# Moving the x transposes of tiles 6 to 10 from SA bank 1 to the Y bank, with the PE waits that go with the move

A Trainium2 kernel in raw Bass, reviewed for correctness before it was run.

## The reference

~~~python
import numpy as np
import jax
import jax.numpy as jnp
def _softmax(x, axis=-1):
    return jax.nn.softmax(x, axis=axis)
def _gelu(x):
    return jax.nn.gelu(x, approximate=True)
def _silu(x):
    return jax.nn.silu(x)
def _sigmoid(x):
    return jax.nn.sigmoid(x)
def _layernorm(x, axis=-1, eps=1e-05):
    m = jnp.mean(x, axis=axis, keepdims=True)
    v = jnp.var(x, axis=axis, keepdims=True)
    return (x - m) / jnp.sqrt(v + eps)
def _scatter_add(tgt, idx, src, axis=0):
    return tgt.at[idx].add(src)
def _segment_sum(src, seg, n):
    return jax.ops.segment_sum(src, seg, n)
kernel_name = 'mk_cond_resid_d1_seqx_r2_f433bc'
def setup_inputs(seed: int=0):
    np.random.seed(seed)
    _w = jnp.asarray
    def _rec_inputs():
        import jax
        import jax.numpy as jnp
        _rk = jax.random.key(seed)
        x = 7.22e-05 + 1 * jax.random.normal(jax.random.fold_in(_rk, 1), (16, 512, 512), jnp.float32)
        _lenS = 512 - jax.random.randint(jax.random.fold_in(_rk, 7), (16,), 0, max(1, 512 // 4) + 1, jnp.int32)
        _lenS2 = 512 - jax.random.randint(jax.random.fold_in(_rk, 8), (16,), 0, max(1, 512 // 4) + 1, jnp.int32)
        cond_1024 = 0.00782532 + 1.00527 * jax.random.normal(jax.random.fold_in(_rk, 11), (16, 512), jnp.float32)
        return (x, cond_1024)
    x, cond_1024 = _rec_inputs()
    def _L0_cond_setup():
        import jax, jax.numpy as jnp
        import numpy as np
        EPS = 1e-06
        HEADS = 16
        def _layernorm(x, weight=None):
            mu = jnp.mean(x, axis=-1, keepdims=True)
            var = jnp.var(x, axis=-1, keepdims=True)
            y = (x - mu) / jnp.sqrt(var + EPS)
            return y if weight is None else y * weight
        def _apply_rope(x, position):
            e = x.shape[-1]
            t = x.shape[-2]
            x_rope, x_pass = (x[..., :e // 2], x[..., e // 2:])
            xr = x_rope.reshape(*x_rope.shape[:-1], -1, 2)
            pos = position[:t].reshape(1, 1, t, -1, 2)
            cos, sin = (pos[..., 0], pos[..., 1])
            x0, x1 = (xr[..., 0], xr[..., 1])
            rot = jnp.stack([x0 * cos - x1 * sin, x1 * cos + x0 * sin], axis=-1)
            rot = rot.reshape(*rot.shape[:-2], -1)
            return jnp.concatenate([rot.astype(x.dtype), x_pass], axis=-1)
        key = jax.random.key(seed)
        ks = jax.random.split(key, 8)
        B, T, D, TD = (8, 512, 512, 512)
        e = D // HEADS
        s = 0.02
        return {'x': jax.random.normal(ks[0], (B, T, D), jnp.float32), 'time': jax.random.normal(ks[1], (B, 1, TD), jnp.float32), 'position': jax.random.normal(ks[2], (T, e // 4, 2), jnp.float32), 'mod_w': jax.random.normal(ks[3], (TD, 3 * D), jnp.float32) * s, 'mod_b': jax.random.normal(ks[4], (3 * D,), jnp.float32) * s, 'w_qkv': jax.random.normal(ks[5], (D, 3 * D), jnp.float32) * s, 'w_out': jax.random.normal(ks[6], (D, D), jnp.float32) * s, 'q_norm_w': jnp.ones((e,), jnp.float32), 'k_norm_w': jnp.ones((e,), jnp.float32)}
    _L0_cond_all = _L0_cond_setup()
    _L0_cond_in = {k: v for k, v in _L0_cond_all.items() if k in ('position', 'mod_w', 'mod_b', 'w_qkv', 'w_out', 'q_norm_w', 'k_norm_w')}
    del _L0_cond_all
    return {'x': x, 'cond_1024': cond_1024, 'L0_cond_position': _L0_cond_in['position'], 'L0_cond_mod_w': _L0_cond_in['mod_w'], 'L0_cond_mod_b': _L0_cond_in['mod_b'], 'L0_cond_w_qkv': _L0_cond_in['w_qkv'], 'L0_cond_w_out': _L0_cond_in['w_out'], 'L0_cond_q_norm_w': _L0_cond_in['q_norm_w'], 'L0_cond_k_norm_w': _L0_cond_in['k_norm_w']}
def reference(x, cond_1024, L0_cond_position, L0_cond_mod_w, L0_cond_mod_b, L0_cond_w_qkv, L0_cond_w_out, L0_cond_q_norm_w, L0_cond_k_norm_w):
    import jax
    import jax.numpy as jnp
    def _L0_cond_ref(x, time, position, mod_w, mod_b, w_qkv, w_out, q_norm_w, k_norm_w):
        import jax, jax.numpy as jnp
        import numpy as np
        EPS = 1e-06
        HEADS = 16
        def _layernorm(x, weight=None):
            mu = jnp.mean(x, axis=-1, keepdims=True)
            var = jnp.var(x, axis=-1, keepdims=True)
            y = (x - mu) / jnp.sqrt(var + EPS)
            return y if weight is None else y * weight
        def _apply_rope(x, position):
            e = x.shape[-1]
            t = x.shape[-2]
            x_rope, x_pass = (x[..., :e // 2], x[..., e // 2:])
            xr = x_rope.reshape(*x_rope.shape[:-1], -1, 2)
            pos = position[:t].reshape(1, 1, t, -1, 2)
            cos, sin = (pos[..., 0], pos[..., 1])
            x0, x1 = (xr[..., 0], xr[..., 1])
            rot = jnp.stack([x0 * cos - x1 * sin, x1 * cos + x0 * sin], axis=-1)
            rot = rot.reshape(*rot.shape[:-2], -1)
            return jnp.concatenate([rot.astype(x.dtype), x_pass], axis=-1)
        B, T, D = x.shape
        H = HEADS
        e = D // H
        h = _layernorm(x)
        mod = jax.nn.silu(time) @ mod_w + mod_b
        shift, scale, gate = jnp.split(mod, 3, axis=-1)
        h = h * (scale + 1.0) + shift
        qkv = (h @ w_qkv).reshape(B, T, 3, H, e).transpose(2, 0, 3, 1, 4)
        q, k, v = (qkv[0], qkv[1], qkv[2])
        q = _apply_rope(_layernorm(q, q_norm_w), position)
        k = _apply_rope(_layernorm(k, k_norm_w), position)
        scores = jnp.einsum('bhqe,bhke->bhqk', q, k) / jnp.sqrt(jnp.asarray(e, q.dtype))
        attn = jax.nn.softmax(scores, axis=-1)
        o = jnp.einsum('bhqk,bhke->bhqe', attn, v)
        o = o.transpose(0, 2, 1, 3).reshape(B, T, D)
        return o @ w_out * gate
    x = x + _L0_cond_ref(x, cond_1024[:, None, :], L0_cond_position, L0_cond_mod_w, L0_cond_mod_b, L0_cond_w_qkv, L0_cond_w_out, L0_cond_q_norm_w, L0_cond_k_norm_w)
    return x
_drawn_inputs = setup_inputs
def setup_inputs(seed=0):
    import zlib
    import numpy as np
    out = dict(_drawn_inputs(seed))
    spreads = {'L0_cond_q_norm_w': (1.0, 0.6), 'L0_cond_k_norm_w': (1.0, 0.6)}
    factors = {'cond_1024': 2.747,
     'L0_cond_position': 4.199,
     'L0_cond_mod_w': 2.69,
     'L0_cond_mod_b': 8.0,
     'L0_cond_w_qkv': 2.695,
     'L0_cond_w_out': 2.688}
    for name, (base, spread) in spreads.items():
        noise = np.random.default_rng([zlib.crc32(name.encode()), seed]).standard_normal(out[name].shape)
        drawn = base * np.exp(spread * noise) if base else spread * noise
        out[name] = jnp.asarray(drawn.astype(out[name].dtype))
    for name, factor in factors.items():
        out[name] = (out[name] * factor).astype(out[name].dtype)
    return out
~~~

## The kernel before

This version passed the check below.

Parts that the change does not touch are left out, as marked.

~~~python
from contextlib import ExitStack
import concourse.bass as bass
from concourse import mybir
ALU = mybir.AluOpType
ACT = mybir.ActivationFunctionType
AX = mybir.AxisListType
F32 = mybir.dt.float32
F32R = mybir.dt.float32r
P = 128
NEWTON = 4
FIRST_TILES = ((0, 1), (1, 4), (4, 6))
FT = 6
def cond_attention_kernel(nc, x, cond, position, mod_w, mod_b, w_qkv, w_out, q_norm_w, k_norm_w, out):
    NB, T, D = x.shape
    E = q_norm_w.shape[0]
    H = D // E
    TT = T // P
    DT = D // P
    HG = P // E
    NG = H // HG
    R = E // 2
    PAIRS = R // 2
    EPS = 1e-6
    SCALE = float(E) ** -0.5
    NT = NB * TT
    NS = NB * NG
    assert TT == 4 and DT == 4 and HG == 4 and NG == 4 and NT == NS
    LAST = NS - 1
    mod_rows = nc.dram_tensor("mod_rows", (NB, 3 * D), F32, kind="Internal").ap()
    x_t = x.rearrange("b (t p) d -> b t p d", p=P)
    out_t = out.rearrange("b (t p) d -> b t p d", p=P)
    def tile(n):
        return 0 <= n < NT
    def group(g):
# ... lines 35 to 47 left out
    with ExitStack() as ctx:
        def sb(name, shape, dt=F32):
            return ctx.enter_context(nc.sbuf_tensor(name, shape, dt))
        def sem(name):
            return ctx.enter_context(nc.semaphore(name))
# ... lines 53 to 91 left out
        SA = ctx.enter_context(nc.psum_tensor("SA", [P, 2, 512], F32))
        SM = ctx.enter_context(nc.psum_tensor("SM", [P, 2, 512], F32))
        MB = ctx.enter_context(nc.psum_tensor("MB", [P, 2, 512], F32))
        O = ctx.enter_context(nc.psum_tensor("O", [P, 512], F32))
        Y = ctx.enter_context(nc.psum_tensor("Y", [P, 512], F32))
# ... lines 97 to 112 left out
        siluT_done, mod_partial, mod_first, mod_product = (
            sem("siluT_done"), sem("mod_partial"), sem("mod_first"), sem("mod_product"))
        h_hi, squared, raw_out, v_out, o_out, qk_high = (
            sem("h_hi"), sem("squared"), sem("raw_out"), sem("v_out"), sem("o_out"), sem("qk_high"))
        cT_out, s_exp, sum_ln, sum_ready = sem("cT_out"), sem("s_exp"), sem("sum_ln"), sem("sum_ready")
        root_ln, root_guess = sem("root_ln"), sem("root_guess")
        first_ln = [sem("first_ln0"), sem("first_ln1"), sem("first_ln2")]
# ... lines 120 to 122 left out
        x_stats, ss_done, newton_step, x_norm, qk_norm = (
            sem("x_stats"), sem("ss_done"), sem("newton_step"), sem("x_norm"), sem("qk_norm"))
        x_scaled, h_lo, qk_low, max_out, o_scaled, y_gated = (
            sem("x_scaled"), sem("h_lo"), sem("qk_low"), sem("max_out"), sem("o_scaled"), sem("y_gated"))
        keys_summed, pass_set = sem("keys_summed"), sem("pass_set")
        o_high, o_low, last_high, last_low, wout_low = (
# ... lines 129 to 141 left out
        modw_rows = rows[:, 1].rearrange("p t j n -> p (t j n)").rearrange("p (j c n) -> p j c n", j=2, c=DT)
        modw_raw = [modw_rows[:, 0], modw_rows[:, 1],
                    probs[:, 2]]
        bias_rows = [vals[:, 0, 0, :], vals[:, 0, 1, :], sum_inv[:]]
        oT_rows = oT[:].rearrange("p a b n -> p a (b n)")
        cond_sb = oT_rows[0:NB, 0, :]
        silu_sb = squares[0:NB, :]
        siluT = gate[:, 0:DT * E].rearrange("p (c b) -> p c b", c=DT)
        parts_sb = oT_rows[:, 1:4, :]
        mod_sb = oT_rows[0:NB, 1:4, :]
        sel_first = gated[:, P:2 * P]
        sel = gated[:, 2 * P:2 * P + NB]
        wout_raw = probs[:, 3]
        w_mean = gated[:, 0:DT * 2 * H].rearrange("p (j c h) -> p j c h", j=2, c=DT)
        pos_sb = xres[:, 0:TT * R].rearrange("p (t c) -> p t c", t=TT)
        norm_w = xres[:, TT * R:TT * R + 2 * E].rearrange("p (j e) -> p j e", j=2)
        first_x = [xin[:, 0, :], xin[:, 1, :], vals[:, 0, 2, :], vals[:, 0, 3, :]]
        last_gated = [rows[:, 0, t, 0, :] for t in range(TT)]
        last_res = [shift_scale[:, 0, :], shift_scale[:, 1, :], rows[:, 0, 2, 1, :], rows[:, 0, 3, 1, :]]
        last_hi = [hT_hi[:, i].rearrange("p c t -> p (c t)") for i in range(2)] + [qk_hi[:, 0, j, :] for j in range(2)]
        last_lo = [hT_lo[:, i].rearrange("p c t -> p (c t)") for i in range(2)] + [qk_lo[:, 0, j, :] for j in range(2)]
        last_banks = [MB[:, 1, :], Y[:], SM[:, 1, :], SA[:, 0, :]]
        def x_rows(n):
            return first_x[n] if n < TT else xin[:, n % 2, :]
        def x_buffers(n):
            if n < 2:
                return tuple(a[:, 1, n, :].rearrange("p (c t) -> p c t", c=DT) for a in (qk_hi, qk_lo))
            return hT_hi[:, n % 2], hT_lo[:, n % 2]
        def group_out(g):
            return oT[:, :, g % NG, :] if (g // NG) % 2 else oT[:, g % NG, :, :]
        def tile_out(n):
            return oT[:, n % TT, :, :] if (n // TT) % 2 else oT[:, :, n % TT, :]
        def key_probs(g, t):
            if homes[g][t] == TT:
                return rows[:, 0, 0:2].rearrange("p t j n -> p (t j) n")
            return probs[:, homes[g][t]]
        def head_rows(i):
            return slice(E * i, E * (i + 1))
        def qm_bank(i):
            return SM[:, i, :] if i < 2 else MB[:, i - 2, :]
        def s_bank(i):
            return SA[:, i, :] if i < 2 else SM[:, i - 2, :]
        block = ctx.enter_context(nc.Block())
        @block.sync
        def _(sp):
            sp.dma_start(cond_sb, cond).then_inc(ld_cond, 16)
            sp.dma_start(pos_sb, position.rearrange("(t p) i c -> p t (i c)", p=P)).then_inc(ld_tables, 16)
            for j, w in enumerate((q_norm_w, k_norm_w)):
                sp.dma_start(norm_w[:, j, :], w.rearrange("(a e) -> a e", a=1).to_broadcast([P, E])
# ... lines 191 to 200 left out
            def load_first(n):
                sp.dma_start(x_rows(n), x_t[0, n]).then_inc(ld_first[n], 16)
            load_modulation(1)
            load_modulation(0)
# ... lines 205 to 219 left out
            def load_x(n):
                sp.wait_ge(xT_done, n - 3 if n < TT + 2 else n - 1)
                sp.dma_start(xin[:, n % 2, :], x_t[n // TT, n % TT]).then_inc(ld_x[n % 2], 16)
            def load_gate(b):
# ... lines 224 to 230 left out
            def load_residual(n):
                if n == 0:
                    sp.wait_ge(tables_ready, 1)
                else:
                    sp.wait_ge(st_y, 16 * n)
                sp.dma_start(xres[:], x_t[n // TT, n % TT]).then_inc(ld_res, 16)
# ... lines 237 to 251 left out
            for s in range(LAST + 1):
                if tile(s + 8):
                    load_x(s + 8)
                if s - 4 >= 0 and (s - 4) % TT == 0:
                    load_gate((s - 4) // TT)
                if s == LAST:
                    sp.wait_ge(qkT_done, 2 * (NS - NG))
                    for t in range(TT):
                        sp.dma_start(last_res[t], x_t[NB - 1, t]).then_inc(ld_last[t], 16)
                if s - 5 >= 0:
                    store(s - 5)
                if s - 4 >= 0:
                    load_residual(s - 4)
                if tile(s + 8) and (s + 8) % TT == 0:
                    load_shift_scale((s + 8) // TT)
            load_gate(NB - 1)
            store(NT - 5)
            for t in range(TT):
                sp.wait_ge(last_added[t], 1)
                sp.dma_start(out_t[NB - 1, t], last_res[t]).then_inc(st_y, 16)
            sp.wait_ge(st_y, 16 * NT)
        @block.tensor
        def _(pe):
            def transpose_x(n):
                pe.wait_ge(x_norm, n + 1)
                if n > 0:
                    pe.wait_ge(h_hi, n)
                    pe.wait_ge(h_lo, n)
                if n - 6 >= 0:
                    pe.wait_ge(s_exp, 2 * (TT * (n - 6) + 1) + 2)
                for k in range(DT):
                    mm = pe.transpose(SA[:, 1, k * P:(k + 1) * P], x_rows(n)[:, k * P:(k + 1) * P], ident[:])
                mm.then_inc(xT_done, 1)
            def begin_projection(n, j, bank, count):
                x_hi, _ = x_buffers(n)
                cols = slice(j * D, (j + 1) * D)
                pe.wait_ge(h_hi, n + 1)
                for k in range(count):
                    pe.matmul(bank, x_hi[:, k, :], wqkv_hi[:, k, cols], start=(k == 0), stop=False)
            def project(n, j, bank, begun=0):
                x_hi, x_lo = x_buffers(n)
                cols = slice(j * D, (j + 1) * D)
                pe.wait_ge(h_hi, n + 1)
                if n < 2:
                    pe.wait_ge(w_high[j], 1)
                for k in range(begun, DT):
                    pe.matmul(bank, x_hi[:, k, :], wqkv_hi[:, k, cols], start=(k == 0), stop=False)
                pe.wait_ge(h_lo, n + 1)
                for k in range(DT):
                    pe.matmul(bank, x_lo[:, k, :], wqkv_hi[:, k, cols], start=False, stop=False)
                if n < 2:
                    pe.wait_ge(w_low[j], 1)
                for k in range(DT):
                    mm = pe.matmul(bank, x_hi[:, k, :], wqkv_lo[:, k, cols], start=False, stop=(k == DT - 1))
                mm.then_inc((q_done, k_done, v_done)[j], 1)
            def project_out(n, bank, first, last):
                for m in range(first, last):
                    g, (o, w) = m // 3, ((o_hi, wout_hi), (o_hi, wout_lo), (o_lo, wout_hi))[m % 3]
                    mm = pe.matmul(bank, o[:, g, :], w[:, g, :], start=(m == 0), stop=(m == 11))
                if last == 12:
                    mm.then_inc(y_done, 1)
            def project_last(t, first, last):
                bank = last_banks[t]
                for g in range(first, last):
                    for i, (o, w) in enumerate(((last_hi, wout_hi), (last_hi, wout_lo), (last_lo, wout_hi))):
                        mm = pe.matmul(bank, o[g][:, t * P:(t + 1) * P], w[:, g, :],
                                       start=(g == 0 and i == 0), stop=(g == NG - 1 and i == 2))
                if last == NG:
                    mm.then_inc(y_done, 1)
            def transpose_qk(g, j):
                b, i = g // NG, g % NG
                if i == 0:
                    pe.wait_ge(rope_step, 6 * (TT * b + 3) + 3 * (j + 1))
                if g == 0:
                    pe.wait_ge(v_out, TT)
                elif j == 0:
                    pe.wait_ge(max_out, 2 * TT * g)
                for t in range(TT):
                    mm = pe.transpose(MB[:, j, t * P:(t + 1) * P], rows[:, b % 2, t, j, i * P:(i + 1) * P], ident[:])
                mm.then_inc(qkT_done, 1)
            def scores_by_query(g, t):
                n = TT * g + t
# ... lines 334 to 339 left out
                if g > 0:
                    pe.wait_ge(s_exp, 2 * (n - TT) + 1)
                cols = slice(t * P, (t + 1) * P)
                for i in range(HG):
                    r = head_rows(i)
                    mm = pe.matmul(qm_bank(i), qk_hi[r, g % 2, 0, cols], qk_hi[r, g % 2, 1, :], start=True, stop=True)
                mm.then_inc(qm_done, 1)
            def scores_by_query_half(g, t, half):
                n = TT * g + t
                if t == 0 and half == 0:
                    pe.wait_ge(qk_low, 2 * g + 2)
                pe.wait_ge(max_out, 2 * n + half)
                cols = slice(t * P, (t + 1) * P)
                for i in range(2):
                    r = head_rows(2 * half + i)
                    mm = pe.matmul(MB[:, i, :], qk_hi[r, g % 2, 0, cols], qk_hi[r, g % 2, 1, :], start=True, stop=True)
                mm.then_inc(qm_half, 1)
            def transpose_c(g):
                pe.wait_ge(max_out, 2 * TT * (g + 1))
                if g > 0:
                    pe.wait_ge(s_exp, 2 * TT * g)
                else:
                    pe.wait_ge(raw_out, raw_count(5, 1))
                for t in range(TT):
                    mm = pe.transpose(SA[:, 0, t * P:(t + 1) * P].bitcast(F32R), cst[:, t, :], ident_r[:])
                mm.then_inc(cT_done, 1)
            def scores_by_key(g, t):
                n = TT * g + t
                if t == 0:
                    pe.wait_ge(cT_out, g + 1)
                    if g == 0:
                        pe.wait_ge(h_hi, 6)
                        pe.wait_ge(h_lo, 6)
                if n > 0:
                    pe.wait_ge(s_exp, 2 * n)
                if t == 0 or (group(g + 1) and not late(g + 1)):
                    pe.wait_ge(max_out, 2 * (n + TT - 1) + 1)
                if t == 2 and tile(g + 6):
                    pe.wait_ge(h_hi, g + 7)
                    pe.wait_ge(h_lo, g + 7)
                cols = slice(t * P, (t + 1) * P)
                ring = g % 2
                for a, c in ((qk_hi, qk_hi), (qk_hi, qk_lo), (qk_lo, qk_hi)):
                    for i in range(HG):
                        r = head_rows(i)
                        pe.matmul(s_bank(i), a[r, ring, 1, cols], c[r, ring, 0, :],
                                  start=(a is qk_hi and c is qk_hi), stop=False)
                for i in range(HG):
                    r = head_rows(i)
                    mm = pe.matmul(s_bank(i), ones_r[r, :], cT[r, :], start=False, stop=True)
                mm.then_inc(s_done, 1)
            def weigh_values(g, t):
                n = TT * g + t
                b = g // NG
                pe.wait_ge(s_exp, 2 * n + 2)
                pe.wait_ge(v_out, TT * b + t + 1)
                if t == 0:
                    if g > 0:
                        pe.wait_ge(o_out, g)
                    else:
                        pe.wait_ge(gate_out, 1)
                for i in range(HG):
                    h = HG * (g % NG) + i
                    mm = pe.matmul(O[head_rows(i), :], vals[:, b % 2, t, E * h:E * (h + 1)],
                                   key_probs(g, t)[:, i, :],
                                   start=(t == 0), stop=(t == TT - 1), skip_group_check=True)
                mm.then_inc(pv_step, 1)
            def add_over_keys(g):
                if late(g):
                    pe.wait_ge(first_added, 16 * (g + 1))
                    pe.wait_ge(second_added, 16 * (g + 1))
                else:
                    pe.wait_ge(keys_summed, g + 1)
                parts = (0, 2) if late(g) else (2,)
                for t in parts:
                    for i in range(HG):
                        mm = pe.matmul(Y[head_rows(i), :], ones_r[:, 0:E].bitcast(F32),
                                       key_probs(g, t)[:, i, :],
                                       start=(t == parts[0]), stop=(t == 2), skip_group_check=True)
                mm.then_inc(ones_done, 1)
            def add_last_sums(t):
                for i in range(HG):
                    mm = pe.matmul(MB[head_rows(i), 0, :], ones_r[:, 0:E].bitcast(F32),
                                   key_probs(LAST, t)[:, i, :],
                                   start=(t == 0), stop=(t == 3), skip_group_check=True)
                if t == 3:
                    mm.then_inc(ones_done, 1)
            pe.wait_ge(consts, 5)
            pe.wait_ge(silu_ready, 1)
            for c in range(DT):
                mm = pe.transpose(SA[:, 0, c * NB:(c + 1) * NB], silu_sb[:, c * P:(c + 1) * P], ident[0:NB, 0:NB])
            mm.then_inc(siluT_done, 1)
            def modulation_parts(j, bank):
                pe.wait_ge(ld_mod[j], 16)
                for c in range(DT):
                    mm = pe.matmul(bank[head_rows(c), :], siluT[:, c, :], modw_raw[j][:, c, :],
                                   start=True, stop=True, skip_group_check=True)
                mm.then_inc(mod_partial, 1)
            pe.wait_ge(siluT_ready, 1)
            modulation_parts(1, SM[:, 1, :])
# ... lines 440 to 455 left out
            project(1, 1, MB[:, 0, :])
            pe.wait_ge(v_out, 1)
            project(2, 0, MB[:, 1, :])
            transpose_x(3)
# ... lines 460 to 472 left out
            modulation_parts(2, O[:])
            pe.wait_ge(v_out, 2)
            project(4, 0, Y[:])
            transpose_x(5)
# ... lines 477 to 492 left out
            for s in range(LAST + 1):
# ... lines 494 to 498 left out
                if s > 0:
                    weigh_values(s - 1, 3)
                if s > 0 and tile(s + 4):
                    if s > 1:
                        pe.wait_ge(sum_ln, s - 1)
                    if tile(s + 5):
                        pe.wait_ge(raw_out, raw_count(s + 5, 1))
                    begin_projection(s + 4, 2, Y[:], 2)
                if late(s + 1):
                    scores_by_query_half(s + 1, 0, 0)
                elif group(s + 1):
                    scores_by_query(s + 1, 0)
                if s > 0 and tile(s + 4):
                    project(s + 4, 2, Y[:], 2)
                if late(s + 1):
# ... lines 514 to 518 left out
                if s == LAST:
                    add_last_sums(0)
                n = s - 5 if s < LAST else NT - TT - 1
                if n >= 0:
                    pe.wait_ge(o_high, n + 1)
                    pe.wait_ge(sum_ln, s - 1)
                    if tile(s + 4):
                        pe.wait_ge(v_out, s + 5)
                    if n == 0:
                        pe.wait_ge(wout_low, 1)
                    if s == LAST:
                        pe.wait_ge(y_gated, NT - TT - 1)
                    project_out(n, Y[:], 0, 2)
                if late(s + 1):
                    scores_by_query_half(s + 1, 1, 1)
                elif group(s + 1):
                    scores_by_query(s + 1, 1)
                if n >= 0:
                    pe.wait_ge(o_low, n + 1)
                    project_out(n, Y[:], 2, 4)
                if tile(s + 6):
                    transpose_x(s + 6)
                if n >= 0:
                    project_out(n, Y[:], 4, 12)
                scores_by_key(s, 2)
                if late(s + 1):
                    scores_by_query_half(s + 1, 2, 0)
                if s > 0:
                    if n >= 0:
                        pe.wait_ge(y_gated, n + 1)
                    else:
                        pe.wait_ge(v_out, s + 5)
                    add_over_keys(s - 1)
                weigh_values(s, 1)
                if s == LAST:
                    add_last_sums(1)
                    pe.wait_ge(last_low, 2)
                    project_last(0, 0, 2)
                if late(s + 1):
                    scores_by_query_half(s + 1, 2, 1)
                elif group(s + 1):
                    scores_by_query(s + 1, 2)
                if tile(s + 6):
                    if s > 0:
                        pe.wait_ge(sum_ln, s)
                    else:
                        pe.wait_ge(v_out, s + 5)
                    project(s + 6, 0, Y[:])
                scores_by_key(s, 3)
                if late(s + 1):
                    scores_by_query_half(s + 1, 3, 0)
                weigh_values(s, 2)
                if s == LAST:
                    add_last_sums(2)
                    pe.wait_ge(sum_ln, LAST)
                    project_last(1, 0, 2)
                if tile(s + 6):
                    pe.wait_ge(raw_out, raw_count(s + 6, 0))
                    begin_projection(s + 6, 1, Y[:], 1)
                if late(s + 1):
                    scores_by_query_half(s + 1, 3, 1)
                elif group(s + 1):
                    scores_by_query(s + 1, 3)
                if s == LAST - 1:
                    pe.wait_ge(o_low, NT - TT - 1)
                    pe.wait_ge(sum_ln, s)
                    project_out(NT - TT - 2, Y[:], 0, 12)
                if tile(s + 6):
                    project(s + 6, 1, Y[:], 1)
            weigh_values(LAST, 3)
            add_last_sums(3)
            pe.wait_ge(last_low, 3)
            project_last(0, 2, 3)
            project_last(1, 2, 3)
            project_last(2, 0, 3)
            project_last(3, 0, 3)
            pe.wait_ge(last_low, NG)
            for t in range(TT):
                project_last(t, 3, 4)
        @block.scalar
        def _(act):
            act.preload_act_table_set("natural_log_exp_and_others")
            act.wait_ge(ld_cond, 16)
            act.activation(silu_sb, cond_sb, ACT.Exp, scale=-1.0).then_inc(cond_exp, 1)
            def weight_high(j):
                act.activation(wqkv_hi[:, :, j * D:(j + 1) * D], w_raw[j], ACT.Copy).then_inc(w_high[j], 1)
            def x_high(n):
                act.wait_ge(xT_done, n + 1)
                if n > 3:
                    act.wait_ge(v_done, n - 1)
                act.activation(x_buffers(n)[0].rearrange("p c t -> p (c t)"), SA[:, 1, :], ACT.Copy
                               ).then_inc(h_hi, 1)
            def guess_first_roots(m):
                a, b = FIRST_TILES[m]
                if m == 0:
                    act.wait_ge(stats_set, 2)
                act.wait_ge(first_stat[m], 2 * (b - a))
                act.activation(first_rstd[:, a:b], first_stats[:, a:b, 1], ACT.Ln, bias=eps[:]
                               ).then_inc(first_ln[m], 1)
                act.wait_ge(first_ln[m], 1)
                act.activation(first_rstd[:, a:b], first_rstd[:, a:b], ACT.Exp, scale=-0.5
                               ).then_inc(first_guess[m], 1)
            def guess_roots(n):
                if n >= FT and tile(n):
                    act.wait_ge(x_stats, 2 * (n - FT) + 2)
                act.wait_ge(ss_done, 2 * (n - 1))
                if n > FT:
                    act.wait_ge(x_norm, min(n, NT))
                if n > 2:
                    act.wait_ge(qk_norm, n - 2)
                act.activation(ln_var[:], stats[:, 1:], ACT.Ln, bias=eps[:]).then_inc(root_ln, 1)
                act.wait_ge(root_ln, n - 1)
                act.activation(rstd[:], ln_var[:], ACT.Exp, scale=-0.5).then_inc(root_guess, 1)
            def move_qk(n, j, bank):
                b, t = n // TT, n % TT
                act.wait_ge((q_done, k_done)[j], n + 1)
                if t == 0 and j == 0:
                    if b > 1:
                        act.wait_ge(qkT_done, 2 * NG * (b - 1))
                    elif b == 1:
                        act.wait_ge(mod_partial, 2)
                act.activation(rows[:, b % 2, t, j, :], bank, ACT.Copy).then_inc(raw_out, 1)
            def square(n, j):
                act.wait_ge(raw_out, raw_count(n, j))
# ... lines 643 to 646 left out
            def move_v(n, bank):
                b, t = n // TT, n % TT
                act.wait_ge(v_done, n + 1)
                if n == 0:
                    act.wait_ge(parts_out, 2)
                elif n < TT:
                    act.wait_ge(xT_done, 4)
                elif n == TT:
                    act.wait_ge(w_low[2], 1)
                if b > 1:
                    act.wait_ge(pv_step, TT * (NG * (b - 2) + 3) + t + 1)
                act.activation(vals[:, b % 2, t, :], bank, ACT.Copy).then_inc(v_out, 1)
            def move_c(g):
                act.wait_ge(cT_done, g + 1)
                if g > 0:
                    act.wait_ge(s_done, TT * g)
                act.activation(cT[:], SA[:, 0, :], ACT.Copy).then_inc(cT_out, 1)
            def high_qk(g, j):
                act.wait_ge(qkT_done, 2 * g + j + 1)
                if g == 1:
                    act.wait_ge(v_done, 2)
                elif g > 1:
                    act.wait_ge(s_done, TT * (g - 1))
                if g == 0 and j == 0:
# ... lines 671 to 673 left out
            def move_o(g):
# ... lines 675 to 678 left out
                if b > 0:
                    act.wait_ge(o_low, g - NG + 1)
                act.activation(group_out(g), O[:].rearrange("p (t n) -> p t n", t=TT), ACT.Copy).then_inc(o_out, 1)
            def output_high(n):
                act.wait_ge(o_scaled, NG * (n // TT + 1))
                if n > 0:
                    act.wait_ge(y_done, n)
                act.activation(o_hi[:], tile_out(n), ACT.Copy).then_inc(o_high, 1)
            def log_sums(g, sums):
                act.wait_ge(ones_done, g + 1)
# ... lines 689 to 696 left out
            def key_exponentials(g, t, half):
# ... lines 698 to 730 left out
                if half == 0:
                    act.activation(a[:, 2:4, :], SM[:], ACT.Exp).then_inc(s_exp, 1)
                else:
                    act.activation(a[:, 0:2, :], SA[:], ACT.Exp).then_inc(s_exp, 1)
            guess_first_roots(0)
            for j in (1, 0):
                act.wait_ge(mod_first, 2 - j)
                act.activation(shift_scale[:, j, :], MB[:, j, :], ACT.Copy, bias=float(j)).then_inc(mod_out, 1)
            act.wait_ge(w_centred[0], 1)
            weight_high(0)
            x_high(0)
            for j in (1, 0):
                act.wait_ge(mod_product, 2 - j)
                act.activation(mod_sb[:, j, :], SM[0:NB, j, :], ACT.Copy, bias=float(j)).then_inc(mod_out, 1)
            guess_first_roots(1)
            act.wait_ge(ld_w[2], 16)
# ... lines 747 to 751 left out
            act.wait_ge(ld_wout, 16)
            act.activation(wout_hi[:], wout_raw, ACT.Copy).then_inc(wout_high, 1)
            square(0, 0)
            move_qk(1, 0, MB[:, 0, :])
# ... lines 756 to 786 left out
            act.wait_ge(mod_product, 3)
            act.activation(mod_sb[:, 2, :], O[0:NB, :], ACT.Copy).then_inc(gate_out, 1)
            square(4, 1)
            move_qk(5, 0, Y[:])
# ... lines 791 to 836 left out
        def _(dve):
            dve.wait_ge(consts, 5)
            dve.tensor_copy(ident_r[:], ident[:]).then_inc(ident_ready, 1)
            dve.memset(eps[:], EPS).then_inc(stats_set, 1)
            dve.memset(stats[:], 1.0).then_inc(stats_set, 1)
# ... lines 842 to 862 left out
            def first_statistics(m):
                a, b = FIRST_TILES[m]
                for n in range(a, b):
                    dve.wait_ge(*((ld_first[n], 16) if n < TT else (ld_x[n % 2], 16)))
                    dve.bn_stats(bn[:, n % TT, :], x_rows(n)).then_inc(first_stat[m], 1)
                dve.wait_ge(first_stat[m], b - a)
                for n in range(a, b):
# ... lines 870 to 882 left out
            def x_statistics(n):
                dve.wait_ge(ld_x[n % 2], 16 * ((n - TT) // 2 + 1))
                if n > FT:
                    dve.wait_ge(x_stats, 2 * (n - FT))
                dve.bn_stats(bn[:, 0, :], x_rows(n)).then_inc(x_stats, 1)
            def aggregate_x(n):
                dve.wait_ge(x_stats, 2 * (n - FT) + 1)
                if n > FT:
                    dve.wait_ge(x_norm, n)
                dve.bn_aggr(stats[:, 0:2], bn[:, 0, :]).then_inc(x_stats, 1)
# ... lines 893 to 899 left out
            def inverse_roots(n):
                done = NEWTON * (n - 2)
                if n >= FT and tile(n):
                    dve.wait_ge(x_stats, 2 * (n - FT) + 2)
                dve.wait_ge(ss_done, 2 * (n - 1))
                if n > 2:
# ... lines 906 to 914 left out
            def normalize_x(n):
                if n < FT:
                    dve.wait_ge(first_step[0 if n == 0 else 1 if n < TT else 2], NEWTON)
                    mean, scale = first_stats[:, n, 0:1], first_rstd[:, n:n + 1]
                else:
                    dve.wait_ge(newton_step, NEWTON * (n - 1))
                    mean, scale = stats[:, 0:1], rstd[:, 0:1]
                if n == 0:
                    dve.wait_ge(mod_out, 2)
                elif n % TT == 0:
                    dve.wait_ge(ld_ss, 16 * (n // TT))
                xt = x_rows(n)
                dve.scalar_tensor_tensor(xt, xt, mean, shift_scale[:, 1, :], ALU.subtract, ALU.mult
                                         ).then_inc(x_scaled, 1)
                dve.wait_ge(x_scaled, n + 1)
                dve.scalar_tensor_tensor(xt, xt, scale, shift_scale[:, 0, :], ALU.mult, ALU.add
                                         ).then_inc(x_norm, 1)
            def normalize_qk(n):
                dve.wait_ge(newton_step, NEWTON * (n + 1))
                dve.wait_ge(squared, 2 * n + 2)
                qk = rows[:, (n // TT) % 2, n % TT, :, :].rearrange("p j (h e) -> p (j h) e", e=E)
                dve.tensor_tensor(qk, qk, rstd[:, 1:].unsqueeze(2).to_broadcast([P, 2 * H, E]), ALU.mult
                                  ).then_inc(qk_norm, 1)
            def x_low(n):
                dve.wait_ge(h_hi, n + 1)
                x_hi, x_lo = x_buffers(n)
                dve.tensor_tensor(x_lo.rearrange("p c t -> p (c t)"), SA[:, 1, :],
                                  x_hi.rearrange("p c t -> p (c t)").bitcast(F32), ALU.subtract
                                  ).then_inc(h_lo, 1)
            def low_qk(g, j):
                dve.wait_ge(qk_high, 2 * g + j + 1)
                dve.scalar_tensor_tensor(qk_lo[:, g % 2, j, :], MB[:, j, :], pass_w[:, j:j + 1],
                                         qk_hi[:, g % 2, j, :].bitcast(F32), ALU.mult, ALU.subtract
                                         ).then_inc(qk_low, 1)
            def maxima(g, t):
                dve.wait_ge(qm_done, TT * g + t + 1)
                if t == 0 and g > 0:
                    dve.wait_ge(cT_done, g)
                heads = cst[:, t, :].rearrange("p (h e) -> p h e", e=E)
                for half, bank in enumerate((SM, MB)):
                    dve.tensor_reduce(heads[:, 2 * half:2 * half + 2, 0], bank[:], AX.X, ALU.max, negate=True
                                      ).then_inc(max_out, 1)
            def late_maxima(g, t, half):
                dve.wait_ge(qm_half, 2 * (TT * (g - (NT - 5)) + t) + half + 1)
                if t == 0 and half == 0:
                    dve.wait_ge(cT_done, g)
                heads = cst[:, t, :].rearrange("p (h e) -> p h e", e=E)
                dve.tensor_reduce(heads[:, 2 * half:2 * half + 2, 0], MB[:], AX.X, ALU.max, negate=True
                                  ).then_inc(max_out, 1)
            def sum_keys(g):
                dve.wait_ge(first_added, 16 * (g + 1))
# ... lines 966 to 1145 left out
        def _(pool):
            pool.memset(ident[:], 0.0).then_inc(consts, 1)
            for rows_of_bias in bias_rows:
                pool.memset(rows_of_bias, 0.0).then_inc(bias_set, 1)
# ... lines 1150 to 1176 left out
            def add_keys(g, t):
                pool.wait_ge(s_exp, 2 * (TT * g + t) + 2)
                pool.wait_ge(pv_step, TT * g + t)
                pool.dma_start(key_probs(g, t - 1).rearrange("p h n -> p (h n)"),
                               key_probs(g, t).rearrange("p h n -> p (h n)"), accum_op=ALU.add
                               ).then_inc(first_added if t == 1 else second_added, 16)
            def scale_o(g):
                o = group_out(g)
# ... lines 1185 to 1224 left out
_INS = ["x", "cond_1024", "L0_cond_position", "L0_cond_mod_w", "L0_cond_mod_b", "L0_cond_w_qkv",
        "L0_cond_w_out", "L0_cond_q_norm_w", "L0_cond_k_norm_w"]
def kernel(**inputs):
# ... lines 1228 to 1233 left out
    for name in _INS:
        a = _np.ascontiguousarray(inputs[name])
        arrays[f"in_{name}_dram"] = a
        args.append(nc.dram_tensor(f"in_{name}_dram", a.shape, _mybir.dt.from_np(a.dtype),
                                   kind="ExternalInput").ap())
    shape = tuple(inputs["x"].shape)
    args.append(nc.dram_tensor("out_0_dram", shape, _mybir.dt.float32, kind="ExternalOutput").ap())
# ... lines 1241 to 1244 left out
~~~

## The change

In the first five steps no output projection uses the `Y` bank yet, so it is idle between the V projection and the key sums. The change transposes x tiles 6 to 10 into `Y` through a new `x_bank(n)`, so that `scores_by_key(s, 2)` no longer has to wait for both halves of the x copy to leave `SA[:, 1, :]`. The waits follow the bank: the transpose waits for the V copy out of `Y`, and the later user of `Y` waits for `h_hi` and `h_lo`. From tile 11 on the old scheme is kept.

~~~diff
--- before.py
+++ after.py
@@ -162,8 +162,10 @@
         last_lo = [hT_lo[:, i].rearrange("p c t -> p (c t)") for i in range(2)] + [qk_lo[:, 0, j, :] for j in range(2)]
         last_banks = [MB[:, 1, :], Y[:], SM[:, 1, :], SA[:, 0, :]]
         def x_rows(n):
             return first_x[n] if n < TT else xin[:, n % 2, :]
+        def x_bank(n):
+            return Y[:] if FT <= n < FT + 5 else SA[:, 1, :]
         def x_buffers(n):
             if n < 2:
                 return tuple(a[:, 1, n, :].rearrange("p (c t) -> p c t", c=DT) for a in (qk_hi, qk_lo))
             return hT_hi[:, n % 2], hT_lo[:, n % 2]
@@ -276,12 +278,14 @@
                 pe.wait_ge(x_norm, n + 1)
                 if n > 0:
                     pe.wait_ge(h_hi, n)
                     pe.wait_ge(h_lo, n)
-                if n - 6 >= 0:
-                    pe.wait_ge(s_exp, 2 * (TT * (n - 6) + 1) + 2)
+                if FT <= n < FT + 5:
+                    pe.wait_ge(v_out, n - 1)
+                elif n >= FT:
+                    pe.wait_ge(s_exp, 2 * (TT * (n - FT) + 1) + 2)
                 for k in range(DT):
-                    mm = pe.transpose(SA[:, 1, k * P:(k + 1) * P], x_rows(n)[:, k * P:(k + 1) * P], ident[:])
+                    mm = pe.transpose(x_bank(n)[:, k * P:(k + 1) * P], x_rows(n)[:, k * P:(k + 1) * P], ident[:])
                 mm.then_inc(xT_done, 1)
             def begin_projection(n, j, bank, count):
                 x_hi, _ = x_buffers(n)
                 cols = slice(j * D, (j + 1) * D)
@@ -373,9 +377,9 @@
                 if n > 0:
                     pe.wait_ge(s_exp, 2 * n)
                 if t == 0 or (group(g + 1) and not late(g + 1)):
                     pe.wait_ge(max_out, 2 * (n + TT - 1) + 1)
-                if t == 2 and tile(g + 6):
+                if t == 2 and g >= 5 and tile(g + 6):
                     pe.wait_ge(h_hi, g + 7)
                     pe.wait_ge(h_lo, g + 7)
                 cols = slice(t * P, (t + 1) * P)
                 ring = g % 2
@@ -546,9 +550,10 @@
                 if s > 0:
                     if n >= 0:
                         pe.wait_ge(y_gated, n + 1)
                     else:
-                        pe.wait_ge(v_out, s + 5)
+                        pe.wait_ge(h_hi, s + 7)
+                        pe.wait_ge(h_lo, s + 7)
                     add_over_keys(s - 1)
                 weigh_values(s, 1)
                 if s == LAST:
                     add_last_sums(1)
@@ -560,10 +565,8 @@
                     scores_by_query(s + 1, 2)
                 if tile(s + 6):
                     if s > 0:
                         pe.wait_ge(sum_ln, s)
-                    else:
-                        pe.wait_ge(v_out, s + 5)
                     project(s + 6, 0, Y[:])
                 scores_by_key(s, 3)
                 if late(s + 1):
                     scores_by_query_half(s + 1, 3, 0)
@@ -605,9 +608,9 @@
             def x_high(n):
                 act.wait_ge(xT_done, n + 1)
                 if n > 3:
                     act.wait_ge(v_done, n - 1)
-                act.activation(x_buffers(n)[0].rearrange("p c t -> p (c t)"), SA[:, 1, :], ACT.Copy
+                act.activation(x_buffers(n)[0].rearrange("p c t -> p (c t)"), x_bank(n), ACT.Copy
                                ).then_inc(h_hi, 1)
             def guess_first_roots(m):
                 a, b = FIRST_TILES[m]
                 if m == 0:
@@ -937,9 +940,9 @@
                                   ).then_inc(qk_norm, 1)
             def x_low(n):
                 dve.wait_ge(h_hi, n + 1)
                 x_hi, x_lo = x_buffers(n)
-                dve.tensor_tensor(x_lo.rearrange("p c t -> p (c t)"), SA[:, 1, :],
+                dve.tensor_tensor(x_lo.rearrange("p c t -> p (c t)"), x_bank(n),
                                   x_hi.rearrange("p c t -> p (c t)").bitcast(F32), ALU.subtract
                                   ).then_inc(h_lo, 1)
             def low_qk(g, j):
                 dve.wait_ge(qk_high, 2 * g + j + 1)
~~~

## The check

The check is the build for the chip, then a run in the instruction-level simulator with its race detector on. The run must end, and the outputs must be finite and agree with the reference within bounds. The ways it can end:

A. it passes
B. a data race: two accesses to the same memory (SBUF, PSUM or DRAM) that nothing orders, a PSUM bank conflict among them
C. a semaphore race: a wait that different increments can meet, or an increment or clear that is not ordered with a wait and can change what the wait sees
D. deadlock or hang: instructions wait on each other for ever, whether the build finds the cycle, the simulator stops, or the run times out
E. NaN or inf turns up in an output or on the way
F. wrong values: finite, but they differ from the reference by more than the check allows
G. a read of memory that was never written or still holds another tile's data, or an access out of bounds
H. the build refuses the kernel: no space, an operand or instruction that the hardware rules do not allow, or a check of the builder such as low-precision accumulation
I. the chip stops the program with an error

## The review, before the run

Sizes: NB = 16, TT = 4, NT = NS = 64, FT = 6. `x_bank(n)` gives `Y` for n = 6..10, which are steps s = 0..4 because the loop calls `transpose_x(s + 6)`. Output projection into `Y` has n = s - 5, so it starts at s = 5. The two ranges do not meet.

**SA[:, 1, :].** `scores_by_key(g, 2)` now waits for `h_hi`/`h_lo` only with `g >= 5 and tile(g + 6)`, which is tile 11 onward. Those are exactly the tiles still transposed into SA, and they keep the `s_exp` wait. Tiles 0 to 5 are covered by `pe.wait_ge(h_hi, 6)` and `pe.wait_ge(h_lo, 6)` in `scores_by_key(0, 0)`. Safe.

**Y before the transpose.** `pe.wait_ge(v_out, n - 1)` is v_out >= s + 5, so V of tile s + 4 has been copied out. For s > 0, K of tile s + 5 left earlier through the `raw_out` wait before `begin_projection`. The sums of group s - 2 left through the `sum_ln` wait of the previous step. Safe.

**Deadlock on that wait.** ACT must run `move_v(s + 4)` before `x_high(s + 6)`. From s = 5 the old code already waits for `v_out, s + 5` ahead of `transpose_x`, so a uniform ACT loop has that order. For s = 0, V of tile 4 is projected before the loop. The ACT loop is not shown, so a small doubt remains.

**Y after the transpose, s = 1..4.** `x_high` reads `Y` on ACT. `x_low` waits for `h_hi` and then reads `Y` on DVE. The next writer is `add_over_keys(s - 1)`, behind `pe.wait_ge(h_hi, s + 7)` and `pe.wait_ge(h_lo, s + 7)`. `project(s + 6, 0, Y[:])` follows after `sum_ln, s`. Safe.

**Y after the transpose, s = 0.** The new pair of waits sits inside `if s > 0:`, so step 0 does not execute it. The old `else: pe.wait_ge(v_out, s + 5)` is deleted, and `scores_by_key(0, 2)` no longer waits for `h_lo` 7. The next writer of `Y` is `project(6, 0, Y[:])`.

Inside `project`, the first wait is `pe.wait_ge(h_hi, n + 1)`, that is 7. Four matmuls with `x_hi` then write `bank`. Only after them comes `pe.wait_ge(h_lo, n + 1)`. `x_low(6)` starts on that same h_hi = 7 and reads all of `Y` as `x_bank(n)`. Four writes of `Y` can therefore run against the DVE read.

The other waits between the transpose and these matmuls:
- `scores_by_key(0, 2)`: s_exp >= 4 and max_out >= 2*(2+3)+1 = 11.
- `weigh_values(0, 1)`: s_exp >= 4, v_out >= 2.
- `scores_by_query(1, 2)`: s_exp >= 5, and presumably max_out >= 12 in the lines left out.

The s_exp values are raised by ACT, not by `x_low(6)`. The max_out values say that DVE finished `maxima(1, 1)`. They would cover `x_low(6)` only if DVE ran it before `maxima(1, 1)`. That is unlikely: `scores_by_query(1, 1)` precedes `transpose_x(6)` on PE, and `x_low` also has to wait for the ACT copy. Were it so, dropping the `h_lo` wait in `scores_by_key` would also gain little.

In the old version `x_low(6)` read SA, and `h_lo` 7 had been waited for long before this point. The hazard is therefore new. It is a write-after-read on one PSUM bank by two engines. The Trainium skill's PSUM page calls such an overlap a bank collision that returns wrong data.

**Other checks.** `hT_hi` reuse is still guarded by `act.wait_ge(v_done, n - 1)`. Shapes match: `Y` is [P, 512] fp32, like `SA[:, 1, :]`. The first matmul of each later group in `Y` has `start=True`, so written bits left by the transposes do no harm. Counts of `xT_done`, `h_hi` and `h_lo` are unchanged. Numerics are unchanged.

**Least trust:** step 0, from `transpose_x(6)` to the first four matmuls of `project(6, 0, Y[:])`.

Chances: A 0.13, B 0.76, C 0.01, D 0.06, E 0.01, F 0.02, G 0.005, H 0.004, I 0.001.

Forecast: B

## The result

The version failed with a data race.

~~~text
PsumBankConflict: PSUM bank conflict (core 0): PE WRITE(Y) and the earlier DVE READ(Y) both use PSUM bank 7, partitions 0-31, and nothing orders them: the earlier instruction is DVE instruction #148 and engine PE is only synchronized with DVE instructions through #147. Two engines may not access one 2048-byte PSUM bank within the same 32-partition quadrant at the same time, reads included and whether or not their bytes overlap (here partitions 0-127 on DVE and 0-127 on PE): the bank is one single-ported RAM per partition and the hardware does not arbitrate. On trn2 the NEFF runs to completion and NRT reports TRAINIUM_NC_ERROR_TYPE_PSUM_COLLISION (NRT_EXEC_COMPLETED_WITH_ERR, code 1004), a colliding read can return corrupted data and a colliding Activation or DVE write is mostly dropped; measured for every pairing of a PE write, an Activation read or write and a DVE read or write in one block, clean across quadrants and across banks. Order the two with a semaphore wait, or put them on different banks. (neuron-cc's scheduler fences such pairs, in a pass concourse does not run; Tile serializes the accesses to each PSUM bank.)
Prior Instruction I-18700 : DVE TensorTensor wait:S[h_hi]>=7 out=[dt.float32r@hT_lo_set:[[1024, 128], [1, 512]]] in=[dt.float32@Y_set:[[512, 128], [1, 512]], dt.float32@hT_hi_set:[[1024, 128], [1, 512]]] op=AluOpType.subtract  update:S[h_lo]++1
Current Instruction I-996 :  PE Matmult wait:S[h_hi]>=7 out=[dt.float32@Y_set:[[512, 128], [1, 512]]] in=[dt.float32r@wqkv_hi_set:[[6144, 128], [1, 512]], dt.float32r@hT_hi_set:[[1024, 128], [1, 128]]] start_tensor_calc=True stop_tensor_calc=False tile_size=(128, 128) tile_position=(0, 0) 
~~~

## The repair

A later version passed the same check. Against the failing version:

~~~diff
--- before.py
+++ after.py
@@ -560,18 +560,20 @@
                     pe.wait_ge(last_low, 2)
                     project_last(0, 0, 2)
                 if late(s + 1):
                     scores_by_query_half(s + 1, 2, 1)
                 elif group(s + 1):
                     scores_by_query(s + 1, 2)
                 if tile(s + 6):
                     if s > 0:
                         pe.wait_ge(sum_ln, s)
+                    else:
+                        pe.wait_ge(h_lo, s + 7)
                     project(s + 6, 0, Y[:])
                 scores_by_key(s, 3)
                 if late(s + 1):
                     scores_by_query_half(s + 1, 3, 0)
                 weigh_values(s, 2)
                 if s == LAST:
                     add_last_sums(2)
                     pe.wait_ge(sum_ln, LAST)
                     project_last(1, 0, 2)
~~~

## Why

**The fault.** The change moves x tile 6 into `Y`, and at step 0 nothing orders the last reader of that tile with the next writer of the bank.

The step is fixed by numbers. `transpose_x(s + 6)` handles tile 6 at s = 0, and `x_bank(6)` is `Y[:]` because FT = 6. The two printed instructions fit this tile:

- The DVE `TensorTensor` waits `S[h_hi]>=7`, reads `Y_set` and updates `h_lo`. That is `x_low(6)`, whose wait is `dve.wait_ge(h_hi, n + 1)`.
- The PE `Matmult` waits `S[h_hi]>=7`, writes `Y_set`, reads `wqkv_hi` and has `start_tensor_calc=True`. That is the k = 0 matmul of `project(6, 0, Y[:])`. `begin_projection(6, 1, Y[:], 1)` also asks for `h_hi` 7, but it comes later, after PE has passed the `h_lo` wait inside `project(6, 0, Y[:])`.

The order of events is as follows.

1. PE transposes tile 6 into `Y`, and `xT_done` becomes 7.
2. ACT runs `x_high(6)`, reads `Y`, and `h_hi` becomes 7.
3. That one increment releases both `x_low(6)` on DVE and the first matmul of `project(6, 0, Y[:])` on PE.
4. In `project` the four `x_hi` matmuls write `bank` before `pe.wait_ge(h_lo, n + 1)` is reached. `h_lo` 7 is the count that says that `x_low(6)` has finished reading.

One edit removed the wait that had covered this, and the replacement does not reach step 0.

- The condition `g >= 5` takes the `h_lo` wait out of `scores_by_key(0, 2)`. That is sound for SA, which tile 6 no longer uses. However, the same wait had also placed PE behind `x_low(6)`.
- The replacement pair `pe.wait_ge(h_hi, s + 7)` and `pe.wait_ge(h_lo, s + 7)` stands inside the outer `if s > 0:` around `add_over_keys(s - 1)`, so step 0 skips it. The old `else` wait on `v_out` before `project(s + 6, 0, Y[:])` was deleted as well. It would not have ordered DVE anyway.

The tool says that PE is synchronized with DVE through #147 while the read is #148. The waits that remain thus reach the DVE instruction just before the read. Which instruction #147 is cannot be told, because the DVE loop is left out.

For s = 1..4 the pair of waits does run, before `add_over_keys(s - 1)` writes `Y`.

**The repair.** It adds one branch:

`else:` / `pe.wait_ge(h_lo, s + 7)`

This stands ahead of `project(s + 6, 0, Y[:])`. At s = 0 it asks for `h_lo` 7. `x_low` increments `h_lo` once per tile, so 7 means tile 6 has been read. `h_hi` need not be repeated: `project` waits for it, and `x_low(6)` itself waits for `h_hi` 7. This is a real ordering on the completion of the reader, so it cures the fault and does not merely silence the check. PE has already issued the transpose that the wait depends on, and the repaired version runs to its end, so no cycle arises there.

The repair changes no other line. `x_bank`, the `v_out` wait in `transpose_x`, the `g >= 5` condition and the pair for s > 0 all stay, and the repaired version passes. Whether the move still saves time at step 0 is not shown.

## On a chip

Yes, if the two accesses overlap in time: the Trainium skill's PSUM page reports that a TensorE write against a VectorE read on one bank and quadrant raises `PSUM_COLLISION` (status 1004), with wrong data returned to the reader, and says the hardware does not arbitrate. A late DVE read could also pick up projection results in place of the transposed x. No chip run of this kernel is shown, so how often the two would meet is open.

## The review in hindsight

The review was right in letter, place and mechanism. The deciding step was to follow step 0 apart from steps 1 to 4: "The new pair of waits sits inside `if s > 0:`, so step 0 does not execute it." It then read `project` in program order and found that four writes of `Y` precede the `h_lo` wait, while `x_low(6)` starts on the same `h_hi` 7. The two instructions in the report are the ones it named.

One link rested on likelihood. Whether the `max_out` waits happen to cover `x_low(6)` depends on the DVE order, which is left out, and the review called that cover "unlikely". The report settles it: PE is synchronized through DVE #147 and the read is #148, so the cover stops one instruction short.

The small doubt about a deadlock through `move_v` ahead of `x_high` is closed by the later version, which keeps that wait and passes.

## What to carry to other kernels

When a value moves to another PSUM bank, list the value's readers on every engine and check that each of them is ordered before the next writer of the new bank, at every loop step and especially the first, where guards such as `if s > 0` can drop waits. A semaphore that releases a second reader does not show that this reader is done; check that the writer waits for a count that is raised after that reader has finished. Before deleting a wait, check which other ordering it supplied by the way, and look inside helpers for writes that precede their waits.
